# A change to a kernel

A Trainium2 kernel in raw Bass. Each change is traced through the code before it is run; then its result is given, and at the end why.

## The inputs

From the reference program:

~~~python
kernel_name = 'mk_sandwich_d1_jaxref_r4_0d2776'
~~~

The reference program's inputs, by name, type and shape:

~~~text
L0_attn_hidden_states: float32 [1, 2048, 1024]
L0_attn_Wq: float32 [1024, 1024]
L0_attn_Wk: float32 [1024, 1024]
L0_attn_Wv: float32 [1024, 1024]
L0_attn_Wo: float32 [1024, 1024]
L0_ffn_gate_codes: int32 [2752, 1024]
L0_ffn_gate_scales: float32 [2752, 16]
L0_ffn_up_codes: int32 [2752, 1024]
L0_ffn_up_scales: float32 [2752, 16]
L0_ffn_down_codes: int32 [1024, 2752]
L0_ffn_down_scales: float32 [1024, 43]
~~~

## The kernel

This version passes the check below. Parts that the changes do not touch are left out, as marked.

~~~python
from contextlib import ExitStack
import numpy as np
import concourse.bass as bass
from concourse import mybir
from concourse.alu_op_type import AluOpType as ALU
F32 = mybir.dt.float32
F16 = mybir.dt.float16
BF16 = mybir.dt.bfloat16
I32 = mybir.dt.int32
U32 = mybir.dt.uint32
ACT = mybir.ActivationFunctionType
AX_X = mybir.AxisListType.X
P = 128
S = 2048
E = 1024
HEADS = 16
D = E // HEADS
HALF = D // 2
I = 2752
BLOCK = 64
ST = S // P
KT = E // P
CH = 512
SC = S // CH
GW = 2 * P
NG = -(-I // GW)
IP = NG * GW
UNITS = KT * GW // CH
EPS = 1e-5
H_SCALE = 2.0 ** 10
W_SCALE = 2.0 ** 14
QKV_DOWN = 2.0 ** -20
P_SCALE = 2.0 ** 15
MASKED = -(2.0 ** 100)
# ... lines 35 to 38 left out
ZERO_CODE = 7
def nf4_line(i, j):
    a, b = np.float32(NF4[i]), np.float32(NF4[j])
    slope = np.float32(np.float64(b) - np.float64(a)) if j > i else np.float32(0.31)
    for k in sorted(range(-60, 61), key=abs):
        d = np.float32(slope + np.float32(k) * np.spacing(slope))
        e0 = np.float32(np.float64(a) - (i - ZERO_CODE) * np.float64(d))
        for m in sorted(range(-8, 9), key=abs):
            e = np.float32(e0 + np.float32(m) * np.spacing(e0))
            if all(np.float32(np.float64(c - ZERO_CODE) * np.float64(d) + np.float64(e)) == v
                   for c, v in ((i, a), (j, b))):
                return float(d), float(e)
    raise ValueError("no such line")
BELOW = [nf4_line(0, 0), nf4_line(1, 2), nf4_line(3, 4), nf4_line(5, 6)]
ABOVE = [nf4_line(8, 9), nf4_line(10, 11), nf4_line(12, 13), nf4_line(14, 15)]
class Signal:
    def __init__(self, sem, credit=0):
        self.sem, self.credit = sem, credit
    def done(self, item):
        return item + 1 + self.credit
    def room(self, item):
        return item + 1
class Loads:
    def __init__(self, sems, n=1):
        self.sems, self.n = sems, n
    def done(self, use):
        return (use + 1) * (16 * self.n)
class Step:
    def __init__(self, u, turn=None):
        self.u, self.turn = u, turn
    def has(self, k, n):
        return self.turn is not None or 0 <= self.u + k < n
    def item(self, k):
        return self.u + k if self.turn is None else self.turn * 2 + (self.u + k)
    def use(self, k):
        return (self.u + k) // 2 if self.turn is None else self.turn + (self.u + k) // 2
    def slot(self, k):
        return (self.u + k) % 2
def pipeline(eng, step, before, after, n):
    lo = after + after % 2
    hi = n - before - before % 2
    for s in range(-before, lo):
        step(Step(s))
    with eng.Fori(0, (hi - lo) // 2) as turn:
        for u in range(2):
            step(Step(lo + u, turn))
    for s in range(hi, n + after):
        step(Step(s))
class Count:
    def __init__(self, sem, base=0):
        self.sem, self.at = sem, base
    def one(self):
        self.at = self.at + 1
        return 1
def build(nc, x, wq, wk, wv, wo, cos, sin, codes, scales, scales_flat, out):
    ctx = ExitStack()
    with ctx:
        def sb(name, shape, dt, c=ctx):
            return c.enter_context(nc.sbuf_tensor(name, shape, dt))
        def ps(name, shape, dt, c):
            return c.enter_context(nc.psum_tensor(name, shape, dt))
        def sem(name):
            return ctx.enter_context(nc.semaphore(name))
        def signal(name, credit=0):
            return Signal(sem(name), credit)
        def loads(name, slots=1, n=1):
            return Loads([sem(f"{name}{i}") for i in range(slots)], n)
        qk_dram = nc.dram_tensor("qk_pairs", (2, HEADS, 2, D, S), F16, kind="Internal").ap()
        x1_dram = nc.dram_tensor("x1_rows", (S, E), F32, kind="Internal").ap()
        region1 = sb("region1", [P, 2 * KT * S], F16)
        region2 = sb("region2", [P, 2 * KT * S], F16)
        hT = region1[:, :].rearrange("p (a k s) -> p a k s", a=2, k=KT)
        o_rows = region1[:, :].bitcast(F32).rearrange("p (t e) -> p t e", t=ST)
        y_rows = region1[:, :].bitcast(F32).rearrange("p (t e) -> p t e", t=ST)
        wv_f32 = region2[:, 0:2 * KT * E].bitcast(F32).rearrange("p (k n) -> p k n", k=KT)
        v_rows = region2[:, :].rearrange("p (t h c) -> p t h c", t=ST, h=HEADS)
        xnT = region2[:, :].rearrange("p (a k s) -> p a k s", a=2, k=KT)
        absmax = sb("absmax", [P, 8], F32)
        allmax = sb("allmax", [P, 8], F32)
        p2 = sb("p2", [P, 8], F32)
        wfac = sb("wfac", [P, 8], F32)
        coef = sb("coef", [P, 8], F32)
        minus_half = sb("minus_half", [P, 1], F32)
        eps = sb("eps", [P, 1], F32)
        c04 = ctx.enter_context(ExitStack())
        ident = sb("ident", [P, P], F32, c04)
        ident_bf = sb("ident_bf", [P, P], BF16, c04)
        mask_f32 = sb("mask_f32", [P, P], F32, c04)
        mask_bf = sb("mask_bf", [P, P], BF16, c04)
        sums = sb("sums", [P, ST, HEADS, SC], F32, c04)
        Q_, K_, O_, V_, G_, U_, D_ = range(7)
        def col(t, n):
            return t[:, n:n + 1]
        def powers(v, chain, a, b):
            v.tensor_scalar(p2[:, a:b], allmax[:, a:b], 2.0 ** -60, 2.0 ** 60, ALU.max, ALU.min).then_inc(chain.sem, chain.one())
            v.wait_ge(chain.sem, chain.at)
            v.tensor_single_scalar(p2[:, a:b].bitcast(U32), p2[:, a:b].bitcast(U32), 0x7F800000,
                                              ALU.bitwise_and).then_inc(chain.sem, chain.one())
            v.wait_ge(chain.sem, chain.at)
            v.reciprocal(wfac[:, a:b], p2[:, a:b]).then_inc(chain.sem, chain.one())
            v.wait_ge(chain.sem, chain.at)
            v.tensor_scalar(wfac[:, a:b], wfac[:, a:b], W_SCALE, None, ALU.mult).then_inc(chain.sem, chain.one())
            v.wait_ge(chain.sem, chain.at)
        def product(v, chain, n, cols, factor):
            v.tensor_scalar(col(coef, n), col(p2, cols[0]), factor, None, ALU.mult).then_inc(chain.sem, chain.one())
            for c in cols[1:]:
                v.wait_ge(chain.sem, chain.at)
                v.tensor_scalar(col(coef, n), col(coef, n), col(p2, c), None, ALU.mult).then_inc(chain.sem, chain.one())
        c01 = ctx.enter_context(ExitStack())
        wv_pair = sb("wv_pair", [P, 2, KT, E], F16, c01)
        c0 = ctx.enter_context(ExitStack())
        flat = sb("flat", [P, 3, I * E // BLOCK // P], F32, c0)
        vmax = sb("vmax", [P, KT], F32, c0)
        d_wv = loads("d_wv", KT)
        d_flat = loads("d_flat", 1, 3)
        s_c0 = sem("s_c0")
        s_max0 = signal("s_max0")
        s_all0 = signal("s_all0")
        s_id = signal("s_id")
        s_fac0 = signal("s_fac0")
        s_wvhi = signal("s_wvhi")
        with nc.Block() as block:
            @block.sync
            def _(sp):
                wv_v = wv.rearrange("(k p) n -> p k n", p=P)
                for m in range(3):
                    sp.dma_start(flat[:, m, :], scales_flat[m]).then_inc(d_flat.sems[0], 16)
                for k in range(KT):
                    sp.dma_start(wv_f32[:, k, :], wv_v[:, k, :]).then_inc(d_wv.sems[k], 16)
            @block.gpsimd
            def _(pool):
                pool.memset(ident[:, :], 0.0).then_inc(s_id.sem, 1)
                pool.memset(mask_f32[:, :], 0.0).then_inc(s_id.sem, 1)
                pool.memset(minus_half[:, :], -0.5).then_inc(s_id.sem, 1)
                pool.memset(eps[:, :], EPS).then_inc(s_id.sem, 1)
                pool.wait_ge(s_id.sem, s_id.done(3))
                pool.affine_select(out=ident[:, :], in_=ident[:, :], compare_op=ALU.not_equal, fill=1.0,
                                   base=0, pattern=[[-1, P]], channel_multiplier=1).then_inc(s_id.sem, 1)
                pool.affine_select(out=mask_f32[:, :], in_=mask_f32[:, :], compare_op=ALU.is_ge, fill=MASKED,
                                   base=0, pattern=[[-1, P]], channel_multiplier=1).then_inc(s_id.sem, 1)
                pool.wait_ge(s_max0.sem, s_max0.done(0))
                pool.partition_all_reduce(allmax[:, V_:D_ + 1], absmax[:, V_:D_ + 1], P,
                                          bass.bass_isa.ReduceOp.max).then_inc(s_all0.sem, 1)
            @block.vector
            def _(v):
                chain = Count(s_c0)
                v.memset(sums[:, :, :, :], 0.0).then_inc(chain.sem, chain.one())
                v.wait_ge(s_id.sem, s_id.done(5))
                v.tensor_copy(ident_bf[:, :], ident[:, :]).then_inc(chain.sem, chain.one())
                v.tensor_copy(mask_bf[:, :], mask_f32[:, :]).then_inc(chain.sem, chain.one())
                v.wait_ge(d_flat.sems[0], d_flat.done(0))
                for m, c in enumerate((G_, U_, D_)):
                    v.tensor_reduce(col(absmax, c), flat[:, m, :], AX_X, ALU.max,
                                               apply_absolute_value=True).then_inc(chain.sem, chain.one())
                for k in range(KT):
                    v.wait_ge(d_wv.sems[k], d_wv.done(0))
                    v.tensor_reduce(col(vmax, k), wv_f32[:, k, :], AX_X, ALU.max,
                                               apply_absolute_value=True).then_inc(chain.sem, chain.one())
                v.wait_ge(chain.sem, chain.at)
                v.tensor_reduce(col(absmax, V_), vmax[:, :], AX_X, ALU.max).then_inc(s_max0.sem, 1)
                v.wait_ge(s_all0.sem, s_all0.done(0))
                powers(v, chain, V_, D_ + 1)
                product(v, chain, 2, [G_], 2.0 ** -24)
                product(v, chain, 4, [G_, U_, D_], 2.0 ** -7)
                v.wait_ge(chain.sem, chain.at)
                v.tensor_scalar(col(coef, 3), col(wfac, G_), 2.0 ** -45, None,
                                ALU.mult).then_inc(s_fac0.sem, 1)
                for k in range(KT):
                    v.wait_ge(s_wvhi.sem, s_wvhi.done(k))
                    v.scalar_tensor_tensor(out=wv_pair[:, 1, k, :], in0=wv_f32[:, k, :], scalar=col(wfac, V_),
                                           in1=wv_pair[:, 0, k, :], op0=ALU.mult, op1=ALU.subtract)
            @block.scalar
            def _(a):
                a.wait_ge(s_fac0.sem, s_fac0.done(0))
                for k in range(KT):
                    a.activation(wv_pair[:, 0, k, :], wv_f32[:, k, :], ACT.Copy,
                                 scale=col(wfac, V_)).then_inc(s_wvhi.sem, 1)
        c0.close()
        def layernorm_stats(v, chain, parts, st, variance):
            for n, part in enumerate(parts):
                v.bn_stats(st[:, 6 * n:6 * n + 6], part).then_inc(chain.sem, chain.one())
            v.wait_ge(chain.sem, chain.at)
            v.sem_inc(chain.sem, chain.one())
            v.bn_aggr(st[:, 12:14], st[:, 0:12]).then_inc(variance.sem, 1)
        def inverse_root(pool, st, own, root, i):
            pool.tensor_tensor(st[:, 13:14], st[:, 13:14], eps[:, :], ALU.add).then_inc(own.sem, 1)
            pool.wait_ge(own.sem, own.done(i))
            pool.tensor_tensor(st[:, 14:15], st[:, 13:14], minus_half[:, :], ALU.pow).then_inc(root.sem, 1)
        c1 = ctx.enter_context(ExitStack())
        xt = sb("xt", [P, 2, E], F32, c1)
        ht = sb("ht", [P, 2, E], F32, c1)
        wst = sb("wst", [P, 2, 3, CH], F32, c1)
        wmax = sb("wmax", [P, 3, ST], F32, c1)
        st1 = sb("st1", [P, 2, 16], F32, c1)
        tp = ps("tp1", [P, 2, KT, P], F32, c1)
        vp = ps("vp", [P, 2, 2, CH], F32, c1)
        d_x = loads("d_x", 2)
        d_ws = loads("d_ws", 2, 3)
        s_c1 = sem("s_c1")
        s_h = signal("s_h", 2)
        s_wm = signal("s_wm", 2)
        s_T1 = signal("s_T1", 2)
        s_thi = signal("s_thi")
        s_tlo = signal("s_tlo", 2)
        s_V = signal("s_V")
        s_vhi = signal("s_vhi")
        s_vlo = signal("s_vlo", 2)
        s_var1 = signal("s_var1")
        s_eps1 = signal("s_eps1")
        s_root1 = signal("s_root1")
        s_fac1 = signal("s_fac1")
        s_all1 = signal("s_all1")
        CHAIN1 = 4
        with nc.Block() as block:
            w_parts = [w.rearrange("r (b n) -> (r b) n", n=CH).rearrange("(i p) n -> i p n", p=P)
                       for w in (wq.rearrange("t p n -> (t p) n"), wk.rearrange("t p n -> (t p) n"), wo)]
            x_tiles = x.rearrange("(t p) e -> t p e", p=P)
            @block.sync
            def _(sp):
                def step(i, it, u):
                    sp.wait_ge(s_h.sem, s_h.room(i))
                    sp.dma_start(xt[:, u, :], x_tiles[bass.ds(i, 1)].rearrange("a p e -> p (a e)")
                                 ).then_inc(d_x.sems[u], 16)
                    sp.wait_ge(s_wm.sem, s_wm.room(i))
                    for m in range(3):
                        sp.dma_start(wst[:, u, m, :], w_parts[m][bass.ds(i, 1)].rearrange("a p e -> p (a e)")
                                     ).then_inc(d_ws.sems[u], 16)
                with sp.Fori(0, ST // 2) as it:
                    for u in range(2):
                        step(it * 2 + u, it, u)
            @block.tensor
            def _(pe):
                pe.sem_inc(s_T1.sem, s_T1.credit)
                def transposes(i, u):
                    pe.wait_ge(s_h.sem, s_h.done(i))
                    pe.wait_ge(s_tlo.sem, s_tlo.room(i))
                    for k in range(KT):
                        mm = pe.transpose(tp[:, u, k, :], ht[:, u, k * P:(k + 1) * P], ident[:, :])
                    mm.then_inc(s_T1.sem, 1)
                def project(i, u):
                    pe.wait_ge(s_tlo.sem, s_tlo.done(i))
                    pe.wait_ge(s_vlo.sem, s_vlo.room(i))
                    for n in range(2):
                        for k in range(KT):
                            for a, b in ((0, 0), (0, 1), (1, 0)):
                                mm = pe.matmul(vp[:, u, n, :], hT[:, a, k, bass.ds(i * P, P)],
                                               wv_pair[:, b, k, n * CH:(n + 1) * CH],
                                               start=(k == 0 and a == b), stop=(k == KT - 1 and a == 1))
                    mm.then_inc(s_V.sem, 1)
                transposes(0, 0)
                with pe.Fori(0, ST // 2 - 1) as it:
                    for u in range(2):
                        transposes(it * 2 + u + 1, 1 - u)
                        project(it * 2 + u, u)
                transposes(ST - 1, 1)
                project(ST - 2, 0)
                project(ST - 1, 1)
            @block.scalar
            def _(a):
                def hi(i, u):
                    a.wait_ge(s_T1.sem, s_T1.done(i))
                    a.activation(hT[:, 0, :, bass.ds(i * P, P)], tp[:, u, :, :], ACT.Copy).then_inc(s_thi.sem, 1)
                def v_hi(i, u):
                    a.wait_ge(s_V.sem, s_V.done(i))
                    a.activation(v_rows[:, bass.ds(i, 1), :, 0:D].rearrange("p a h d -> p (a h) d"),
                                 vp[:, u, :, :].rearrange("p n (h d) -> p (n h) d", d=D), ACT.Copy,
                                 scale=QKV_DOWN).then_inc(s_vhi.sem, 1)
                hi(0, 0)
                with a.Fori(0, ST // 2 - 1) as it:
                    for u in range(2):
                        hi(it * 2 + u + 1, 1 - u)
                        v_hi(it * 2 + u, u)
                hi(ST - 1, 1)
                v_hi(ST - 2, 0)
                v_hi(ST - 1, 1)
            @block.vector
            def _(v):
                for s in (s_h, s_wm, s_tlo, s_vlo):
                    v.sem_inc(s.sem, s.credit)
                def rows(i, it, u):
                    chain = Count(s_c1, i * CHAIN1)
                    v.wait_ge(d_x.sems[u], d_x.done(it))
                    layernorm_stats(v, chain, (xt[:, u, 0:CH], xt[:, u, CH:E]), st1[:, u, :], s_var1)
                    v.wait_ge(d_ws.sems[u], d_ws.done(it))
                    for m in range(3):
                        mx = v.tensor_reduce(wmax[:, m, bass.ds(i, 1)], wst[:, u, m, :], AX_X, ALU.max,
                                             apply_absolute_value=True)
                    mx.then_inc(s_wm.sem, 1)
                    v.wait_ge(s_root1.sem, s_root1.done(i))
                    v.tensor_scalar(st1[:, u, 14:15], st1[:, u, 14:15], H_SCALE, None, ALU.mult).then_inc(chain.sem, chain.one())
                    v.wait_ge(chain.sem, chain.at)
                    v.wait_ge(s_T1.sem, s_T1.room(i))
                    v.tensor_scalar(ht[:, u, :], xt[:, u, :], st1[:, u, 12:13], st1[:, u, 14:15],
                                    ALU.subtract, ALU.mult).then_inc(s_h.sem, 1)
                def lo(i, u):
                    v.wait_ge(s_thi.sem, s_thi.done(i))
                    v.tensor_tensor(hT[:, 1, :, bass.ds(i * P, P)], tp[:, u, :, :],
                                    hT[:, 0, :, bass.ds(i * P, P)], ALU.subtract).then_inc(s_tlo.sem, 1)
                def v_lo(i, u):
                    v.wait_ge(s_vhi.sem, s_vhi.done(i))
                    v.scalar_tensor_tensor(
                        out=v_rows[:, bass.ds(i, 1), :, D:2 * D].rearrange("p a h d -> p (a h) d"),
                        in0=vp[:, u, :, :].rearrange("p n (h d) -> p (n h) d", d=D), scalar=QKV_DOWN,
                        in1=v_rows[:, bass.ds(i, 1), :, 0:D].rearrange("p a h d -> p (a h) d"),
                        op0=ALU.mult, op1=ALU.subtract).then_inc(s_vlo.sem, 1)
                rows(0, 0, 0)
                rows(1, 0, 1)
                lo(0, 0)
                with v.Fori(0, ST // 2 - 1) as it:
                    for u in range(2):
                        rows(it * 2 + u + 2, it + 1, u)
                        lo(it * 2 + u + 1, 1 - u)
                        v_lo(it * 2 + u, u)
                lo(ST - 1, 1)
                v_lo(ST - 2, 0)
                v_lo(ST - 1, 1)
                chain = Count(s_c1, ST * CHAIN1)
                v.wait_ge(s_wm.sem, s_wm.done(ST - 1))
                v.tensor_reduce(absmax[:, 0:3], wmax[:, :, :], AX_X, ALU.max).then_inc(s_fac1.sem, 1)
                v.wait_ge(s_all1.sem, s_all1.done(0))
                powers(v, chain, Q_, O_ + 1)
                product(v, chain, 0, [Q_, K_], 2.0 ** -11)
                product(v, chain, 1, [V_, O_], 2.0 ** -18)
                v.wait_ge(chain.sem, chain.at)
            @block.gpsimd
            def _(pool):
                with pool.Fori(0, ST // 2) as it:
                    for u in range(2):
                        pool.wait_ge(s_var1.sem, s_var1.done(it * 2 + u))
                        inverse_root(pool, st1[:, u, :], s_eps1, s_root1, it * 2 + u)
                pool.wait_ge(s_fac1.sem, s_fac1.done(0))
                pool.partition_all_reduce(allmax[:, 0:3], absmax[:, 0:3], P,
                                          bass.bass_isa.ReduceOp.max).then_inc(s_all1.sem, 1)
        c1.close()
        c01.close()
        c2 = ctx.enter_context(ExitStack())
        cos_sb = sb("cos_sb", [P, S], F32, c2)
        sin_sb = sb("sin_sb", [P, S], F32, c2)
        wt = sb("wt", [P, 2, KT, P], F32, c2)
        wt_pair = sb("wt_pair", [P, 2, 2, KT, P], F16, c2)
        swap = sb("swap", [P, 2, CH], F32, c2)
        rot = sb("rot", [P, 2, 2, CH], F32, c2)
        r_pair = sb("r_pair", [P, 2, 2, S], F16, c2)
        pq = ps("pq", [P, SC, CH], F32, c2)
        d_tab = loads("d_tab", 1, 2)
        d_wt = loads("d_wt", 2)
        d_qk = loads("d_qk", 2, 8)
        s_wthi = signal("s_wthi")
        s_wtlo = signal("s_wtlo", 2)
        s_pq = signal("s_pq", 2 * SC)
        s_sw = signal("s_sw")
        s_t1 = signal("s_t1", SC)
        s_t2 = signal("s_t2", 2)
        s_r = signal("s_r")
        s_rhi = signal("s_rhi", 2)
        s_rlo = signal("s_rlo", 2)
        JT = 2 * KT
        with nc.Block() as block:
            @block.sync
            def _(sp):
                for u in range(2):
                    sp.sem_inc(d_qk.sems[u], 16 * 8)
                def load(t, u):
                    sp.wait_ge(s_wtlo.sem, s_wtlo.room(t * 2 + u))
                    w = (wq, wk)[u]
                    sp.dma_start(wt[:, u, :, :], w[bass.ds(t, 1)].rearrange("a p (k c) -> p (a k) c", c=P)
                                 ).then_inc(d_wt.sems[u], 16)
                def store(t, u):
                    sp.wait_ge(s_rlo.sem, s_rlo.done((t * 2 + u) * SC + SC - 1))
                    for part in range(2):
                        for odd in range(2):
                            for h in range(2):
                                r0 = (odd * 2 + h) * HALF
                                sp.dma_start(
                                    qk_dram[u, bass.ds(t * 2 + h, 1), part, odd * HALF:(odd + 1) * HALF, :]
                                    .rearrange("a r s -> (a r) s"),
                                    r_pair[r0:r0 + HALF, u, part, :]).then_inc(d_qk.sems[u], 16)
                load(0, 0)
                sp.dma_start(cos_sb[:, :], cos).then_inc(d_tab.sems[0], 16)
                sp.dma_start(sin_sb[:, :], sin).then_inc(d_tab.sems[0], 16)
                load(0, 1)
                with sp.Fori(0, KT - 1) as t:
                    for u in range(2):
                        load(t + 1, u)
                        store(t, u)
                for u in range(2):
                    store(KT - 1, u)
                for u in range(2):
                    sp.wait_ge(d_qk.sems[u], d_qk.done(KT))
            @block.tensor
            def _(pe):
                pe.sem_inc(s_pq.sem, s_pq.credit)
                with pe.Fori(0, KT) as t:
                    for u in range(2):
                        j = t * 2 + u
                        pe.wait_ge(s_wtlo.sem, s_wtlo.done(j))
                        for c in range(SC):
                            pe.wait_ge(s_t1.sem, s_t1.room(j * SC + c))
                            for k in range(KT):
                                for a, b in ((0, 0), (0, 1), (1, 0)):
                                    mm = pe.matmul(pq[:, c, :], wt_pair[:, u, a, k, :],
                                                   hT[:, b, k, c * CH:(c + 1) * CH],
                                                   start=(k == 0 and a == b), stop=(k == KT - 1 and a == 1))
                            mm.then_inc(s_pq.sem, 1)
            @block.scalar
            def _(a):
                a.sem_inc(s_rhi.sem, s_rhi.credit)
                def weights(t, u):
                    a.wait_ge(d_wt.sems[u], d_wt.done(t))
                    a.wait_ge(s_pq.sem, s_pq.room((t * 2 + u) * SC + SC - 1))
                    a.activation(wt_pair[:, u, 0, :, :], wt[:, u, :, :], ACT.Copy,
                                 scale=col(wfac, (Q_, K_)[u])).then_inc(s_wthi.sem, 1)
                def swaps(t, u, c):
                    n = (t * 2 + u) * SC + c
                    a.wait_ge(s_pq.sem, s_pq.done(n))
                    a.wait_ge(s_t2.sem, s_t2.room(n))
                    a.activation(swap[0:64, c % 2, :], pq[64:128, c, :], ACT.Copy)
                    a.activation(swap[64:128, c % 2, :], pq[0:64, c, :], ACT.Copy).then_inc(s_sw.sem, 1)
                def hi(t, u, c):
                    a.wait_ge(s_r.sem, s_r.done((t * 2 + u) * SC + c))
                    if c == 0:
                        a.wait_ge(d_qk.sems[u], d_qk.done(t))
                    a.activation(r_pair[:, u, 0, c * CH:(c + 1) * CH], rot[:, c % 2, 0, :], ACT.Copy,
                                 scale=QKV_DOWN).then_inc(s_rhi.sem, 1)
                def tile(t, u, last):
                    for c in range(SC):
                        swaps(t, u, c)
                        if c == 1 and not last:
                            weights(t + u, 1 - u)
                        hi(t, u, c)
                weights(0, 0)
                with a.Fori(0, KT - 1) as t:
                    tile(t, 0, False)
                    tile(t, 1, False)
                tile(KT - 1, 0, False)
                tile(KT - 1, 1, True)
            @block.vector
            def _(v):
# ... lines 477 to 479 left out
                def weights(t, u):
                    v.wait_ge(s_wthi.sem, s_wthi.done(t * 2 + u))
                    v.scalar_tensor_tensor(out=wt_pair[:, u, 1, :, :], in0=wt[:, u, :, :],
                                           scalar=col(wfac, (Q_, K_)[u]), in1=wt_pair[:, u, 0, :, :],
                                           op0=ALU.mult, op1=ALU.subtract).then_inc(s_wtlo.sem, 1)
# ... lines 485 to 508 left out
                tile(KT - 1, 0, False)
                tile(KT - 1, 1, True)
        c2.close()
        order = [15, 3, 11, 7, 14, 2, 10, 6, 13, 1, 9, 5, 12, 0, 8, 4]
# ... lines 513 to 515 left out
        NT, NCH = len(tiles), sum(chunks)
        S_RING, P_RING, T_RING, PT_RING = 5, 8, 2, 4
        assert NCH % S_RING == NCH % P_RING == NCH % T_RING == NCH % PT_RING == 0
        def width(m, c):
            return min(SC, tiles[m][1] + 1 - SC * c)
        place = [(m, c) for m in range(NT) for c in range(chunks[m])]
        LAG_EXP, LAG_T, LAG_PV = 4, 6, 8
        def slots(eng, slot):
            def look(t, z, last):
                def at(lag):
                    g0 = z - lag
                    if g0 < 0 or (last and g0 >= NCH):
                        return None
                    return (t, g0, t * NCH + g0) if g0 < NCH else (t + 1, g0 - NCH, t * NCH + g0)
                return at
# ... lines 531 to 535 left out
            for z in range(LAG_PV, LAG_PV + NCH):
                slot(look(HEADS // 2 - 1, z, True))
        c3 = ctx.enter_context(ExitStack())
        q_sb = sb("q_sb", [P, 2, S], F16, c3)
# ... lines 540 to 561 left out
        with nc.Block() as block:
# ... lines 563 to 577 left out
            def _(pool):
                with pool.Fori(0, HEADS // 2) as t:
                    for m in range(NT):
                        pool.wait_ge(s_cm.sem, s_cm.done(t * NT + m))
                        pool.tensor_tensor(nbias[:, m:m + 1], mx[:, m, 0:1], col(coef, 0),
                                           ALU.mult).then_inc(s_nb.sem, 1)
            @block.tensor
            def _(pe):
                for s in (s_QK, s_PT, s_PV):
                    pe.sem_inc(s.sem, s.credit)
                def logits(t, g0, g):
# ... lines 589 to 595 left out
                    for part in range(2):
                        mm = pe.matmul(bank, q_sb[:, u, qt * P:(qt + 1) * P],
                                       k_sb[:, u, part, c * CH:c * CH + w * P],
                                       start=(part == 0), stop=(part == 1 and not diagonal))
                    if diagonal:
                        mm = pe.matmul(sp_[:, g0 % S_RING, (w - 1) * P:w * P], ident_bf[:, :],
                                       mask_bf[:, :], start=False, stop=True)
                    mm.then_inc(s_QK.sem, 1)
                def transposes(t, g0, g):
                    w = width(*place[g0])
                    pe.wait_ge(s_P.sem, s_P.done(g))
                    pe.wait_ge(s_ptlo.sem, s_ptlo.room(g))
                    for k in range(w):
                        mm = pe.transpose(tp3[:, g0 % T_RING, k * P:(k + 1) * P],
                                          probs[:, g0 % P_RING, k * P:(k + 1) * P], ident[:, :])
                    mm.then_inc(s_PT.sem, 1)
                def times_v(t, g0, g):
                    m, c = place[g0]
# ... lines 614 to 617 left out
                    for k in range(width(m, c)):
# ... lines 619 to 622 left out
                        pe.matmul(op[:, :], pt_pair[:, g0 % PT_RING, 0, at], v_at,
                                  start=(kt == 0), stop=False)
                        mm = pe.matmul(op[:, 0:D], pt_pair[:, g0 % PT_RING, 1, at], v_hi_at,
                                       start=False, stop=(kt == qt))
                    mm.then_inc(s_PV.sem, 1)
                def slot(at):
                    for lag, stage in ((0, logits), (LAG_T, transposes), (LAG_PV, times_v)):
                        if at(lag):
                            stage(*at(lag))
# ... lines 632 to 635 left out
                def exponentials(t, g0, g):
                    m, c = place[g0]
                    (u, qt), w = tiles[m], width(m, c)
                    if c == 0:
                        a.wait_ge(s_nb.sem, s_nb.done(t * NT + m))
                    a.wait_ge(s_PT.sem, s_PT.room(g))
                    a.activation(probs[:, g0 % P_RING, 0:w * P], sp_[:, g0 % S_RING, 0:w * P],
                                 ACT.Exp, bias=nbias[:, m:m + 1], scale=col(coef, 0),
                                 accum_out=sums[:, qt, bass.ds(t * 2 + u, 1), c:c + 1]
                                 .rearrange("p a c -> p (a c)")).then_inc(s_P.sem, 1)
                def hi(t, g0, g):
                    w = width(*place[g0])
                    a.wait_ge(s_PT.sem, s_PT.done(g))
                    a.wait_ge(s_PV.sem, s_PV.room(g))
                    a.activation(pt_pair[:, g0 % PT_RING, 0, 0:w * P], tp3[:, g0 % T_RING, 0:w * P],
                                 ACT.Copy, scale=P_SCALE).then_inc(s_pthi.sem, 1)
                def p_v_lo(t, g0, g):
                    m, c = place[g0]
                    if c == chunks[m] - 1:
                        a.wait_ge(s_PV.sem, s_PV.done(g))
                        a.wait_ge(s_o.sem, s_o.room(t * NT + m))
                        a.activation(o_lo[:, m % 2, :], op[:, D:2 * D], ACT.Copy).then_inc(s_olo.sem, 1)
                def slot(at):
                    for lag, stage in ((LAG_EXP, exponentials), (LAG_T, hi), (LAG_PV, p_v_lo)):
                        if at(lag):
                            stage(*at(lag))
                slots(a, slot)
            @block.vector
            def _(v):
                for s in (s_ptlo, s_o):
                    v.sem_inc(s.sem, s.credit)
                def maximum(t, g0, g):
                    m, c = place[g0]
                    v.wait_ge(s_QK.sem, s_QK.done(g))
                    v.tensor_reduce(mx[:, m, c:c + 1], sp_[:, g0 % S_RING, 0:width(m, c) * P], AX_X, ALU.max,
                                    negate=True).then_inc(s_mx.sem, 1)
                def tile_maximum(t, g0, g):
                    m, c = place[g0]
                    if c == chunks[m] - 1:
                        v.wait_ge(s_mx.sem, s_mx.done(g))
                        if c:
                            v.tensor_reduce(mx[:, m, 0:1], mx[:, m, 0:c + 1], AX_X,
                                            ALU.min).then_inc(s_cm.sem, 1)
                        else:
                            v.sem_inc(s_cm.sem, 1)
                def lo(t, g0, g):
                    w = width(*place[g0])
                    v.wait_ge(s_pthi.sem, s_pthi.done(g))
                    v.scalar_tensor_tensor(out=pt_pair[:, g0 % PT_RING, 1, 0:w * P],
                                           in0=tp3[:, g0 % T_RING, 0:w * P], scalar=P_SCALE,
                                           in1=pt_pair[:, g0 % PT_RING, 0, 0:w * P], op0=ALU.mult,
                                           op1=ALU.subtract).then_inc(s_ptlo.sem, 1)
                def output(t, g0, g):
                    m, c = place[g0]
                    u, qt = tiles[m]
                    if c == chunks[m] - 1:
                        v.wait_ge(s_olo.sem, s_olo.done(t * NT + m))
                        o_at = o_rows[:, qt, bass.ds((t * 2 + u) * D, D)]
                        v.tensor_tensor(o_at, op[:, 0:D], o_lo[:, m % 2, :], ALU.add).then_inc(s_o.sem, 1)
                def slot(at):
                    for lag, stage in ((0, maximum), (LAG_PV, output), (0, tile_maximum), (LAG_T, lo)):
                        if at(lag):
                            stage(*at(lag))
# ... lines 699 to 738 left out
        def scaled_variance(v, st, n, variance):
            v.tensor_scalar(st[:, 13:14], st[:, 13:14], col(coef, n), col(coef, n), ALU.mult, ALU.mult
                            ).then_inc(variance.sem, 1)
        def norm_scale(v, chain, st, n):
            v.tensor_scalar(st[:, 14:15], st[:, 14:15], col(coef, n), None, ALU.mult).then_inc(chain.sem, chain.one())
            v.wait_ge(chain.sem, chain.at)
            return v.tensor_scalar(st[:, 15:16], st[:, 12:13], st[:, 14:15], -1.0, ALU.mult, ALU.mult)
        with nc.Block() as block:
# ... lines 747 to 755 left out
                def load(st):
                    i, u = st.item(1), st.slot(1)
                    sp.wait_ge(d_x1.sems[u], d_x1.done(st.use(1)))
                    sp.wait_ge(s_xn.sem, s_xn.room(i))
                    sp.dma_start(xres[:, u, :], x_tiles[bass.ds(i, 1)].rearrange("a p e -> p (a e)")
                                 ).then_inc(d_xr.sems[u], 16)
                def step(st):
                    if st.has(-1, ST):
                        i, u = st.item(-1), st.slot(-1)
                        sp.wait_ge(s_x1.sem, s_x1.done(i))
                        sp.dma_start(x1_dram[bass.ds(i * P, P), :], xres[:, u, :]).then_inc(d_x1.sems[u], 16)
                    if st.has(1, ST):
                        load(st)
# ... lines 769 to 772 left out
            def _(pool):
                with pool.Fori(0, ST // 2) as it:
                    for u in range(2):
                        pool.wait_ge(s_var4.sem, s_var4.done(it * 2 + u))
                        inverse_root(pool, st4[:, u, 0:16], s_eps4, s_root4, it * 2 + u)
                        pool.wait_ge(s_var5.sem, s_var5.done(it * 2 + u))
                        inverse_root(pool, st4[:, u, 16:36], s_eps5, s_root5, it * 2 + u)
            @block.tensor
            def _(pe):
# ... lines 782 to 784 left out
                def step(st):
                    if st.has(1, ST):
# ... lines 787 to 789 left out
                        for k in range(KT):
                            mm = pe.transpose(tp4[:, k, :], on[:, k * P:(k + 1) * P], ident[:, :])
                        mm.then_inc(s_t4.sem, 1)
                    if st.has(0, ST):
                        i, u = st.item(0), st.slot(0)
                        pe.wait_ge(s_ol4.sem, s_ol4.done(i))
                        pe.wait_ge(s_ap.sem, s_ap.room(i))
                        for n in range(2):
                            for k in range(KT):
                                for a, b in ((0, 0), (0, 1), (1, 0)):
                                    mm = pe.matmul(ap4[:, u, n, :], oT[:, u, a, k, :],
                                                   wo_pair[:, b, k, n * CH:(n + 1) * CH],
                                                   start=(k == 0 and a == b), stop=(k == KT - 1 and a == 1))
                        mm.then_inc(s_mm.sem, 1)
                    if st.has(-1, ST):
                        i, u = st.item(-1), st.slot(-1)
                        pe.wait_ge(s_xn.sem, s_xn.done(i))
                        pe.wait_ge(s_xlo.sem, s_xlo.room(i))
                        for k in range(KT):
                            mm = pe.transpose(tp5[:, k, :], xn[:, u, k * P:(k + 1) * P], ident[:, :])
                        mm.then_inc(s_t5.sem, 1)
                pipeline(pe, step, 2, 2, ST)
            @block.scalar
# ... lines 813 to 944 left out
        LEAD = 2 * UNITS
        PER = 3 * UNITS
        EVS = 2 * SC
        ADDS = 8 * SC
        LINE_ROOM = [-2, -2, -1, 0, 1, 1, 2, 3]
# ... lines 950 to 964 left out
        def unit_place(r, par):
            m, q = divmod(r, UNITS)
            cols = slice(q * CH, (q + 1) * CH)
            if m == 0:
                return 2, wd[:, 0, cols], wd[:, 1, cols], q
            return m - 1, wgu[:, 1 - par, m - 1, 0, cols], wgu[:, 1 - par, m - 1, 1, cols], q
        def groups(eng, body):
            with eng.Fori(0, (NG - 1) // 2) as it:
                for par in range(2):
                    body(it * 2 + par, par, False)
            body(NG - 1, (NG - 1) % 2, True)
        assert NG % 2 == 1 and LEAD % 2 == 0 and PER % 2 == 0
        with nc.Block() as block:
            @block.sync
            def _(sp):
                def load(n, slot, m, g, q):
                    sp.wait_ge(s_c7.sem, s_c7.room(n))
                    sp.wait_ge(s_w.sem, s_w.room(n))
                    cols = slice(q * CH, (q + 1) * CH)
                    sp.dma_start(cst[:, slot, :], codes[m][bass.ds(g, 1), :, cols].rearrange("a p c -> p (a c)")
                                 ).then_inc(d_st.sems[slot], 16)
                    for half in range(2):
                        sp.dma_start(sst[half * BLOCK:(half + 1) * BLOCK, slot, :],
                                     scales[m][bass.ds(g, 1), half, cols].to_broadcast([BLOCK, CH])
                                     ).then_inc(d_st.sems[slot], 16)
                for n in range(LEAD):
                    load(n, n % 2, n // UNITS, 0, n % UNITS)
                def body(g, par, last):
                    for r in range(UNITS if last else PER):
                        m, _, _, q = unit_place(r, par)
                        load(g * PER + (LEAD + r), r % 2, m, g if r < UNITS else g + 1, q)
# ... lines 996 to 999 left out
                def rows(st):
                    if st.has(1, ST):
                        i, u = st.item(1), st.slot(1)
                        sp.wait_ge(d_out.sems[u], d_out.done(st.use(1)))
                        sp.dma_start(x1t[:, u, :], x1_tiles[bass.ds(i, 1)].rearrange("a p e -> p (a e)")
                                     ).then_inc(d_x1l.sems[u], 16)
                    if st.has(0, ST):
                        i, u = st.item(0), st.slot(0)
                        sp.wait_ge(s_out.sem, s_out.done(i))
                        sp.dma_start(out_tiles[bass.ds(i, 1)].rearrange("a p e -> p (a e)"), x1t[:, u, :]
                                     ).then_inc(d_out.sems[u], 16)
# ... lines 1011 to 1014 left out
            def _(pool):
                pool.memset(y_rows[:, :, :], 0.0).then_inc(s_z.sem, 1)
                with pool.Fori(0, ST // 2) as it:
                    for u in range(2):
                        pool.wait_ge(s_var6.sem, s_var6.done(it * 2 + u))
                        inverse_root(pool, st6[:, u, :], s_eps6, s_root6, it * 2 + u)
            @block.tensor
            def _(pe):
                pe.sem_inc(s_u.sem, s_u.credit)
                pe.sem_inc(s_y.sem, s_y.credit)
                def body(g, par, last):
                    def gate_up(c):
                        tok = slice(c * CH, (c + 1) * CH)
                        for t in range(2):
                            e = c * 2 + t
                            pe.wait_ge(s_it.sem, s_it.room(g * EVS + e))
                            for m, s in ((0, s_g), (1, s_u)):
                                for k in range(KT):
                                    col0 = k * GW + t * P
                                    for a, b in ((0, 0), (0, 1), (1, 0)):
                                        mm = pe.matmul(gp[:, e % 2, m, :], wgu[:, par, m, a, col0:col0 + P],
                                                       xnT[:, b, k, tok], start=(k == 0 and a == b),
                                                       stop=(k == KT - 1 and a == 1))
                                mm.then_inc(s.sem, 1)
                    def down(c):
                        pe.wait_ge(s_ilo.sem, s_ilo.done(g * EVS + (c * 2 + 1)))
                        for j in range(SC):
                            for n in range(2):
                                d = c * 8 + j * 2 + n
                                pe.wait_ge(s_add.sem, s_add.room(g * ADDS + d))
                                for t in range(2):
                                    for a, b in ((0, 0), (0, 1), (1, 0)):
                                        mm = pe.matmul(yp[:, d % 4, :], inter[:, c % 2, a, t, j * P:(j + 1) * P],
                                                       wd[:, b, t * E + n * CH:t * E + (n + 1) * CH],
                                                       start=(t == 0 and a == b), stop=(t == 1 and a == 1))
                                mm.then_inc(s_y.sem, 1)
                    pe.wait_ge(s_wlo.sem, s_wlo.done(g * PER + (LEAD - 1)))
                    gate_up(0)
# ... lines 1053 to 1064 left out
                def one_line(n, k):
                    slope = (BELOW + ABOVE)[k][0]
                    a.wait_ge(s_use.sem, n * 6 + (6 + LINE_ROOM[k]))
                    a.activation(line[:, k % 4, :], code7[:, :], ACT.Identity, scale=slope,
                                 bias=offsets[:, k:k + 1]).then_inc(s_L.sem, 1)
                def lines_below(n, slot, use):
                    a.wait_ge(d_st.sems[slot], d_st.done(use))
                    a.wait_ge(s_L.sem, s_L.done(n * 8 + (-1)))
                    a.activation(code7[:, :], cst[:, slot, :], ACT.Identity, bias=offsets[:, 8:9]
                                 ).then_inc(s_c7.sem, 1)
                    a.wait_ge(s_c7.sem, s_c7.done(n))
                    for k in range(4):
                        one_line(n, k)
                def lines_above(n):
                    for k in range(4, 8):
                        one_line(n, k)
                def first_high(n):
                    m, q = divmod(n, UNITS)
                    a.wait_ge(s_w.sem, s_w.done(n))
                    a.activation(wgu[:, 0, m, 0, q * CH:(q + 1) * CH], below[:, n % 2, :], ACT.Copy,
                                 scale=col(wfac, G_ + m)).then_inc(s_whi.sem, 1)
# ... lines 1086 to 1092 left out
                    def weight_high(r):
                        m, hi_out, _, _ = unit_place(r, par)
                        a.wait_ge(s_w.sem, s_w.done(g * PER + (LEAD + r)))
                        if r < UNITS:
                            a.wait_ge(s_y.sem, s_y.done(g * ADDS + (-1)))
                        else:
                            a.wait_ge(s_u.sem, s_u.done(g * EVS + (-1)))
                        a.activation(hi_out, below[:, r % 2, :], ACT.Copy, scale=col(wfac, G_ + m)
                                     ).then_inc(s_whi.sem, 1)
                    def inter_high(e):
                        a.wait_ge(s_it.sem, s_it.done(g * EVS + e))
                        a.wait_ge(s_y.sem, s_y.room(g * ADDS + (e // 2 * 8 + 7)))
                        a.activation(inter[:, e // 2 % 2, 0, e % 2, :], sg[:, e % 2, :], ACT.Copy
                                     ).then_inc(s_ihi.sem, 1)
                    def high(of):
                        if of and of[0] == "DQ":
                            weight_high(of[1])
                        elif of:
                            inter_high(of[1])
# ... lines 1112 to 1133 left out
                def norm_rows(i):
                    u = i % 2
                    a.wait_ge(s_rs6.sem, s_rs6.done(i))
                    a.wait_ge(s_out.sem, s_out.room(i))
                    a.activation(yn[:, u, :], y_rows[:, i, :], ACT.Identity, bias=st6[:, u, 15:16],
                                 scale=st6[:, u, 14:15]).then_inc(s_yn.sem, 1)
# ... lines 1140 to 1148 left out
                def first(n, out, k, op):
                    v.wait_ge(s_L.sem, s_L.done(n * 8 + (k + 1)))
                    v.scalar_tensor_tensor(out=out, in0=line[:, k % 4, :], scalar=0.0,
                                           in1=line[:, (k + 1) % 4, :], op0=op, op1=op).then_inc(s_use.sem, 1)
                def more(n, out, k, op):
                    v.wait_ge(s_L.sem, s_L.done(n * 8 + k))
                    v.wait_ge(s_use.sem, n * 6 + (6 + {2: 1, 3: 2, 6: 4, 7: 5}[k]))
                    v.tensor_tensor(out, out, line[:, k % 4, :], op).then_inc(s_use.sem, 1)
# ... lines 1157 to 1172 left out
                def weight_low(n, slot, m, lo_out, hi_out):
                    v.wait_ge(s_whi.sem, s_whi.done(n))
                    v.scalar_tensor_tensor(out=lo_out, in0=below[:, slot, :], scalar=col(wfac, G_ + m),
                                           in1=hi_out, op0=ALU.mult, op1=ALU.subtract).then_inc(s_wlo.sem, 1)
                def first_low(n):
                    m, q = divmod(n, UNITS)
                    cols = slice(q * CH, (q + 1) * CH)
                    weight_low(n, n % 2, m, wgu[:, 0, m, 1, cols], wgu[:, 0, m, 0, cols])
# ... lines 1181 to 1187 left out
                    def add(c, k):
                        d = c * 8 + k
                        j, n = divmod(k, 2)
                        y_at = y_rows[:, c * SC + j, n * CH:(n + 1) * CH]
                        v.wait_ge(s_y.sem, s_y.done(g * ADDS + d))
                        v.wait_ge(s_add.sem, s_add.room(g * ADDS + d))
                        v.tensor_tensor(y_at, yp[:, d % 4, :], y_at, ALU.add).then_inc(s_add.sem, 1)
                    def low(of):
                        if of and of[0] == "DQ":
                            r = of[1]
                            m, hi_out, lo_out, _ = unit_place(r, par)
                            weight_low(g * PER + (LEAD + r), r % 2, m, lo_out, hi_out)
                        elif of:
                            e = of[1]
                            v.wait_ge(s_ihi.sem, s_ihi.done(g * EVS + e))
                            v.tensor_tensor(inter[:, e // 2 % 2, 1, e % 2, :], sg[:, e % 2, :],
                                            inter[:, e // 2 % 2, 0, e % 2, :], ALU.subtract
                                            ).then_inc(s_ilo.sem, 1)
# ... lines 1206 to 1241 left out
                def statistics(i):
                    u = i % 2
                    chain = Count(s_c6, i * CHAIN6)
                    v.wait_ge(s_yn.sem, s_yn.room(i))
                    v.wait_ge(s_add.sem, s_add.done((NG - 1) * ADDS + (i * 2 + 1)))
                    layernorm_stats(v, chain, (y_rows[:, i, 0:CH], y_rows[:, i, CH:E]), st6[:, u, :], s_raw6)
                    v.wait_ge(s_raw6.sem, s_raw6.done(i))
                    scaled_variance(v, st6[:, u, :], 4, s_var6)
                def factors(i):
                    chain = Count(s_c6, i * CHAIN6 + CHAIN6 - 1)
                    v.wait_ge(s_root6.sem, s_root6.done(i))
                    norm_scale(v, chain, st6[:, i % 2, :], 4).then_inc(s_rs6.sem, 1)
                v.wait_ge(s_z.sem, s_z.done(0))
                def output(i):
                    v.wait_ge(d_x1l.sems[i % 2], d_x1l.done(i // 2))
                    v.wait_ge(s_yn.sem, s_yn.done(i))
                    v.tensor_tensor(x1t[:, i % 2, :], x1t[:, i % 2, :], yn[:, i % 2, :], ALU.add
                                    ).then_inc(s_out.sem, 1)
                groups(v, body)
        c5.close()
def kernel(**inputs):
# ... lines 1263 to 1267 left out
    def tiled(w):
        w = np.ascontiguousarray(w)[:, order].reshape(KT, P, KT, P)
        return np.ascontiguousarray(w.transpose(2, 1, 0, 3)).reshape(KT, P, E)
# ... lines 1271 to 1273 left out
    cos = np.ascontiguousarray(np.tile(np.cos(angle.astype(np.float64)).astype(np.float32).T, (4, 1)))
    sin = np.ascontiguousarray(np.tile(np.sin(angle.astype(np.float64)).astype(np.float32).T, (4, 1)))
    def padded(a, axis, n):
        widths = [(0, 0), (0, 0)]
        widths[axis] = (0, n - a.shape[axis])
        return np.pad(np.ascontiguousarray(a), widths)
# ... lines 1280 to 1295 left out
    t = {k: nc.dram_tensor(f"in_{k}", a.shape, mybir.dt.from_np(a.dtype), kind="ExternalInput").ap()
         for k, a in arrays.items()}
    out = nc.dram_tensor("out_0", (S, E), F32, kind="ExternalOutput").ap()
# ... lines 1299 to 1305 left out
~~~

## The check

Each version is built for the chip and then run in the instruction-level simulator with its race detector on. The run must end, and the outputs must be finite and agree with the reference within bounds. A version can fail by a data race, a semaphore race, a deadlock, NaN or inf, wrong values, a read of memory that it has not written, or a refusal by the build. The simulator fills memory that was never written with NaN and refuses most reads of bytes that still belong to an earlier tile. The race detector takes semaphore waits and drains, with what follows from them, as order. Queue order serves between TensorE's matmuls and transposes, except in the row-tile case below; on another engine it does not order a compute instruction's write after an earlier compute instruction's read, whatever the distance. It also counts as data races, when nothing orders them, two engines on one PSUM bank and 32-partition quadrant, reads included; two matmuls from different row tiles of one tiling mode into one bank and quadrant; and two Pool instructions in which different Q7 cores both read or both write the same 16 partitions, the cores being counted from each operand's start partition. A wait on an engine's compute instruction covers its earlier compute instructions. Most reads of SBUF or PSUM bytes last written under another tensor's name are refused, padding included.

## Change 1, to the kernel above

~~~diff
--- before.py
+++ after.py
@@ -273,7 +273,7 @@
                     pe.wait_ge(s_h.sem, s_h.done(i))
                     pe.wait_ge(s_tlo.sem, s_tlo.room(i))
                     for k in range(KT):
-                        mm = pe.transpose(tp[:, u, k, :], ht[:, u, k * P:(k + 1) * P], ident[:, :])
+                        mm = pe.matmul(tp[:, u, k, 0:65], ht[:, u, k * P:(k + 1) * P], ident[:, 0:65], start=True, stop=True)
                     mm.then_inc(s_T1.sem, 1)
                 def project(i, u):
                     pe.wait_ge(s_tlo.sem, s_tlo.done(i))
~~~

### Trace

1. The diff has one hunk, in the TensorE block of the second Block, inside `transposes(i, u)`. `pe.transpose(tp[:, u, k, :], ht[...], ident[:, :])` becomes `pe.matmul(tp[:, u, k, 0:65], ht[:, u, k*P:(k+1)*P], ident[:, 0:65], start=True, stop=True)`. It touches the PSUM tensor `tp1` ([P, 2, KT, P] F32), reads `ht` and `ident`, and leaves every wait and the increment of `s_T1` as they were.

2. What does the new instruction compute? A matmul gives lhsT.T @ rhs. Here lhsT is `ht[:, u, k*P:(k+1)*P]`, shape [128 tokens, 128 features], and rhs is `ident[:, 0:65]`, shape [128, 65]. The output is [128 features, 65 tokens]: out[f, t] = sum over p of ht[p, f] * ident[p, t] = ht[t, f]. So columns 0 to 64 hold the correct transpose for tokens 0 to 64 of the tile. Columns 65 to 127 of each k block are not written.

3. Are the operands legal? Output: 128 partitions, 65 fp32, 260 bytes. It starts at byte (u*8+k)*512 of the tensor, so each lies within one 2 KiB bank: k = 0..3 in one bank, k = 4..7 in the next. The rhs has 65 fp32 columns, below 512. Both operands are F32, as is the output. Shapes match: K = 128, M = 128, N = 65. An odd count matters for transposes of 1- or 2-byte elements; here the elements are fp32 and the operation is a plain matmul. Nothing printed refuses this.

4. Does `start=True` on four matmuls sharing a bank spoil anything? Each clears the bank's written bits but not data, and each output has its own columns and no accumulation afterwards. Values at columns 0 to 64 survive. The written-bits question closes there.

5. Who reads the unwritten columns? ScalarE `hi(i, u)` waits `s_T1.done(i)` and reads `tp[:, u, :, :]`, that is all 8 blocks of 128 columns, into `hT[:, 0, :, bass.ds(i * P, P)]`. VectorE `lo` reads the same `tp[:, u, :, :]`. Both include columns 65 to 127.

6. Who else could have written those bytes under the name `tp1`? `tp` is created by `ps("tp1", ...)` in `c1`; in this Block the only writer is `transposes`. In the first Block no PSUM tensor exists: `c0` opens only `flat` and `vmax`, and its engines are sync, gpsimd, vector and scalar, with no tensor block. So columns 65 to 127 of every tp1 block were never written by anything in the kernel, under this or another name, when the first `hi(0, 0)` runs.

7. First trip by hand. PE: `sem_inc(s_T1, 2)`; `transposes(0, 0)` waits `s_h >= 0+1+2 = 3` and `s_tlo >= 1`; VectorE's credit gives s_tlo 2 and s_h 2, and `rows(0,0,0)` raises s_h to 3. Eight matmuls write 8*65 columns, and s_T1 becomes 3. ScalarE `hi(0,0)` waits `s_T1.done(0)` = 3, then reads 8*128 columns of slot 0, of which 8*63 = 504 per partition were never written. A middle trip, i = 7, u = 1, and the last, i = 15, u = 1, likewise: each slot's tail columns stay untouched through all 16 tiles.

8. Is order disturbed? The matmul signals the same `s_T1` on the last of the eight, and matmuls complete in program order. `s_tlo.room(i)` guards reuse of the slot against reads from two tiles earlier: at i = 2 it needs s_tlo >= 3, met after `lo(0,0)`. No new race and no changed count, so deadlock does not arise.

9. How would the unwritten read show: as a read refusal, or as NaN further on? The check says unwritten memory is filled with NaN. Thus hi copies NaN into `hT` token columns 65 to 127 of each tile. Next `lo` gives NaN - NaN. `project(0,0)` uses `hT[:, a, k, tokens]` as lhsT, so V rows 65 to 127 become NaN. The check lists a refusal for bytes last written under another tensor's name, which step 6 excludes for these bytes as PSUM had no earlier user. So what marks the fault first is either the NaN met at the ACTIVATE's read, or the label of reading unwritten memory. The filling with NaN makes a read succeed in itself; non-finite values then appear in `hT`.

10. Weighing: the fault is certain on every schedule: 63 of every 128 tokens reach `hi` from PSUM columns that nothing wrote. It will not be finite, so plain wrong values are out. Between E and G, the cause is a read of never-written memory, and the first event is that read in `hi(0, 0)`, ahead of any output. The forecast is failure as an uninitialised read, with NaN on the way as the close alternative.

Verdict before the run: it reads memory that it has not written, or goes out of bounds (chance of passing: 2 in 100).

### Result

The version read memory that it had not written, or went out of bounds.

~~~text
RuntimeError: Attempt to read data for psum tensor tp1 (id: 1) accessed memory that's partially uninitialized
~~~

## Trying a fix

Steps 5 and 6 found it: the message's tensor `tp1` is `tp`, partially uninitialized because columns 65 to 127 of each block have no writer. Each matmul must supply all 128 columns that `hi` and `lo` read; narrowing the readers would lose tokens.

~~~diff
--- before.py
+++ after.py
@@ -274,5 +274,5 @@
                     pe.wait_ge(s_tlo.sem, s_tlo.room(i))
                     for k in range(KT):
-                        mm = pe.matmul(tp[:, u, k, 0:65], ht[:, u, k * P:(k + 1) * P], ident[:, 0:65], start=True, stop=True)
+                        mm = pe.matmul(tp[:, u, k, :], ht[:, u, k * P:(k + 1) * P], ident[:, :], start=True, stop=True)
                     mm.then_inc(s_T1.sem, 1)
                 def project(i, u):
~~~

The identity matmul stays, and eight outputs of 128 columns now fill all 1024 columns of the slot before `s_T1` rises. Each output is 512 bytes and stays inside one bank. Later `start=True` matmuls in that bank clear bits, not data, and nothing accumulates afterwards. Counts and space are unchanged. The remaining risk is rounding of the fp32 product with 1.0 and the added zeros, which should be far inside the bounds. Chance of passing: 95 in 100.

The patched version passed the check.

The run confirms that the version with all 128 columns written passes, its fp32 rounding included; it was not run on a chip. The patch cures the fault and adds no wait. It keeps the change's `pe.matmul` against the identity in place of `pe.transpose`, and gives up the narrowing to 65 columns.

## Why change 1 failed

The rule is the check's own: for most reads, memory must be written before it is read. Before the change, `pe.transpose` into `tp[:, u, k, :]` with `ident[:, :]` wrote every column that the two readers take.

A chip would be harmed (not run): the Trainium skill's PSUM page says that nothing resets the data between kernels within a process, and that the first kernel in a fresh process reads 0.0 there. The unwritten token columns of every tile would therefore carry leftover PSUM contents, or zeros in such a first kernel, into `hT`, in place of the transposed values.

The trace in hindsight. The forecast was right. Steps 5 to 7 decided it, and they hold: the readers take all 128 columns, and nothing has written the tail columns at the first `hi`. Step 9 is false where it says that the NaN filling makes a read succeed in itself, so that `hi` copies NaN into `hT`: the message shows that the read itself is refused. The NaN path through `hT` and `project` was therefore not reached. Step 10's statement that the result will not be finite rests on the same error, since the run stopped at the read, but step 10 still named the uninitialised read as the first event. Step 3's legality finding is borne out as far as the build, since the run got to the read. None of these findings rested on a left-out line.

To carry over. When a change narrows the columns that a matmul or transpose writes in PSUM, compare the written range with the full range each evacuating instruction reads, and look for any other writer of the remainder.
